# A change to a kernel

A Trainium2 kernel in raw Bass. Each change is traced through the code before it is run; then its result is given, and at the end why.

## The inputs

From the reference program:

~~~python
kernel_name = 'mk_gnn_ffn_d2_gnn_r16_6e0166'
~~~

The reference program's inputs, by name, type and shape:

~~~text
x: float32 [6250, 256]
src: int32 [100000]
dst: int32 [100000]
edge_attr_64: float32 [100000, 64]
edge_weight: float32 [100000]
L0_gnn_w_self: float32 [256, 256]
L0_gnn_w_neigh: float32 [256, 256]
L0_ffn_sW1: float32 [256, 256]
L0_ffn_sb1: float32 [256]
L0_ffn_sW2: float32 [256, 128]
L0_ffn_sb2: float32 [128]
L0_ffn_sW3: float32 [128, 256]
L0_ffn_sb3: float32 [256]
L0_ffn_eW1: float32 [4, 256, 128]
L0_ffn_eb1: float32 [4, 128]
L0_ffn_eW2: float32 [4, 128, 64]
L0_ffn_eb2: float32 [4, 64]
L0_ffn_eW3: float32 [4, 64, 256]
L0_ffn_eb3: float32 [4, 256]
L0_ffn_gW: float32 [256, 4]
L0_ffn_gb: float32 [4]
L1_gnn_u: float32 [64, 128]
L1_gnn_W1: float32 [448, 512]
L1_gnn_b1: float32 [512]
L1_gnn_W2: float32 [512, 256]
L1_gnn_b2: float32 [256]
L1_ffn_Wg: float32 [8, 256]
L1_ffn_bg: float32 [8]
L1_ffn_W1: float32 [8, 1024, 256]
L1_ffn_b1: float32 [8, 1024]
L1_ffn_W2: float32 [8, 256, 1024]
L1_ffn_b2: float32 [8, 256]
~~~

## The kernel

This version passes the check below. Parts that the changes do not touch are left out, as marked.

~~~python
import concourse.bass as bass
from concourse import mybir
from contextlib import ExitStack
P = 128
D = 256
N = 6250
NT = -(-N // P)
NP = NT * P
G = 7
NG = NT // G
E = 100000
RUN = 4
NC = -(-E // (P * RUN)) * RUN
EP = NC * P
PAD_KEY = NP
NB = NT + 1
RUNS = NC // RUN
SLOTS = 7
ITS = RUNS // SLOTS
assert ITS * SLOTS == RUNS
QC = 112
QJ = NC // QC
# ... lines 23 to 26 left out
assert QC * QJ == NC
# ... lines 28 to 30 left out
IJ = -(-NI4 // P)
AHEAD = 4
# ... lines 33 to 35 left out
assert NI4 % 8 == 0 and FIRST % 8 == 0
assert COUNT_ITS * SLOTS + 1 == NT + 1
assert COUNT_ITS * SLOTS + NT + 1 - SLOTS <= FIRST
assert RANKS * (NI4 - FIRST) // 8 >= NT + 1
EA = 64
ER = EA + 2
RING = 8
NX = 8
HX = 1024
NBLK = (2 * NP + NX * (P - 1)) // P
NBLK += NBLK % 2
SPARE = NBLK + 2 - 2 * NP // P
CAP = NP + P
ED = D + 1 + NX
assert NG % 2 == 1
LN_EPS = 1e-5
ROWS = 25
HALF_N = P * ROWS
f32 = mybir.dt.float32
i32 = mybir.dt.int32
bf16 = mybir.dt.bfloat16
ALU = mybir.AluOpType
ACT = mybir.ActivationFunctionType
AX = mybir.AxisListType
ds = bass.ds
class Chain:
    def __init__(self, engine, sem, base=0):
        self.engine, self.sem, self.base, self.n = engine, sem, base, 0
    def add(self, instruction):
        self.n += 1
        instruction.then_inc(self.sem, 1)
    def sync(self):
        self.engine.wait_ge(self.sem, self.base + self.n)
def wide(v, n):
    return v[:, :].unsqueeze(2).to_broadcast([P, G, n])
DENSE0_OWN = 59
XN_PARTS = (range(0, 4), range(4, G))
# ... lines 73 to 78 stand in the diff
    def sb(name, shape, dt=f32, scope=None):
        return (scope or ctx).enter_context(nc.sbuf_tensor(name, shape, dt))
    def sem(name):
        return ctx.enter_context(nc.semaphore(name))
    def dram(name, shape, dt=f32):
        return nc.dram_tensor(name, shape, dt, kind="Internal").ap()
    with ctx:
        xn_d = dram("xn_rows", [NP, D])
        edges_d = dram("sorted_edges", [EP, ER])
        item_d = dram("item_rows", [2, NI4 + P], i32)
        xd_d = dram("dispatched", [NX * CAP + SPARE * P, ED])
        hx_d = dram("hidden_parts", [NG * P, 4 * G * P])
        sum_d = dram("summed_rows", [NP + P, D])
        psum = ctx.enter_context(nc.psum_tensor("psum", [P, 8, 512], f32))
        ident = sb("ident", [P, P])
        iota_r = sb("iota_r", [P, P])
        upper = sb("upper", [P, P])
        ones = sb("ones", [P, P])
        xr = sb("xr", [P, NT, D])
        rstd = sb("rstd", [P, NT])
        nmr = sb("nmr", [P, NT])
        sd = sb("sd", [P, G])
        eps = sb("eps", [P, 1])
        early = ctx.enter_context(ExitStack())
        pos_i = sb("pos_i", [P, NC], i32, early)
        acc = sb("acc", [P, NB, D], f32, early)
        s_const = sem("constants")
        s_x = [sem(f"x_loaded{g}") for g in range(len(X_PARTS))]
        s_dst = sem("dst_loaded")
        s_src = sem("src_loaded")
        s_own = sem("vector_own")
        s_sgn = sem("source_counts")
        s_var = sem("variance_ready")
        s_sd = sem("deviation_ready")
        s_ln = sem("rstd_ready")
        s_xn = sem("xn_ready")
        s_xst = [sem(f"xn_stored{h}") for h in range(2)]
        s_cum = sem("counts_ready")
        s_off = sem("offsets_in_psum")
        s_cols = sem("source_rows_loaded")
        s_cols2 = sem("edge_rows_loaded")
        s_ef = sem("edge_rows_as_floats")
        s_et = sem("edge_rows_transposed")
        s_ec = sem("edge_columns_ready")
        s_tab = sem("tables_ready")
        s_tabT = sem("tables_in_rows")
        s_row = sem("rows_ready")
        s_rst = sem("item_tables_moved")
        s_sum2 = sem("counts_summed_up")
        s_z = sem("zero_ready")
        s_xdz = sem("dispatch_zeroed")
        s_turn = sem("turns")
        def alone(engine):
            engine.sem_inc(s_turn, 1)
        def normalise(dve, own, x, g, ln, s_var, s_sd, s_rstd):
            nc.vector.memset(ln["nil"][:, 2:3], 0.0)
            for k in range(G):
                own.add(nc.vector.bn_stats(ln["stats"][:, k, :], x[:, ds(g * G + k, 1), :].squeeze(1)))
            own.sync()
            nc.vector.memset(ln["nil"][:, 0:1], 0.0)
            for k in range(G):
                own.add(nc.vector.bn_aggr(ln["mv"][:, k, :], ln["stats"][:, k, :]))
            own.sync()
            nc.vector.memset(ln["nil"][:, 1:2], 0.0).then_inc(s_var, 1)
            dve.wait_ge(s_sd, g + 1)
            own.add(nc.vector.reciprocal(ln["rstd"][:, :], ln["sd"][:, :]))
            own.sync()
            nc.vector.scalar_tensor_tensor(ln["nmr"][:, :], ln["mv"][:, :, 0], -1.0, ln["rstd"][:, :],
                                           ALU.mult, ALU.mult).then_inc(s_rstd, 1)
        def top_two(own, gt, g1, rev, n):
            for v, o, eq, sc, key, src in (("v1", "o1", "eq", "sc", "k1", "g"), ("v2", "o2", "eq2", "sc2", "k2", "g2")):
                if src == "g2":
                    own.add(nc.vector.scalar_tensor_tensor(gt["g2"][:, :, :], gt["o1"][:, :, :], -1e30, gt["g"][:, :, :], ALU.mult, ALU.add))
                    own.sync()
                own.add(nc.vector.tensor_reduce(g1[v][:, :], gt[src][:, :, :], AX.X, ALU.max))
                own.sync()
                own.add(nc.vector.tensor_tensor(gt[eq][:, :, :], gt[src][:, :, :], wide(g1[v], n), ALU.is_equal))
                own.sync()
                own.add(nc.vector.tensor_tensor(gt[sc][:, :, :], gt[eq][:, :, :], rev[:, 0:n].unsqueeze(1).to_broadcast([P, G, n]), ALU.mult))
                own.sync()
                own.add(nc.vector.tensor_reduce(g1[key][:, :], gt[sc][:, :, :], AX.X, ALU.max))
                own.sync()
                own.add(nc.vector.tensor_tensor(gt[o][:, :, :], gt[sc][:, :, :], wide(g1[key], n), ALU.is_equal))
                own.sync()
        def two_weights(own, g1):
            own.add(nc.vector.tensor_scalar(g1["t"][:, :], g1["x"][:, :], 1.0, None, ALU.add))
            own.sync()
# ... lines 166 to 169 left out
        with ExitStack() as ph:
            it_src = sb("it_src", [P, NC], i32, ph)
            dst_c = sb("dst_c", [P, NC], f32, ph)
            w_c = sb("w_c", [P, NC], f32, ph)
# ... lines 174 to 183 left out
            dst_i = sb("dst_i", [P, NC], i32, ph)
            src_i = sb("src_i", [P, NC], i32, ph)
            dst_f = sb("dst_f", [P, NC], f32, ph)
            src_f = sb("src_f", [P, NC], f32, ph)
            junk = sb("junk", [P, NC], f32, ph)
            junk2 = sb("junk2", [P, NC], f32, ph)
# ... lines 190 to 218 left out
            zero = sb("zero", [P, ED], f32, ph)
            kb = sb("kb", [P, NC], f32, ph)
            halves = [j[:, :].bitcast(bf16).rearrange("p (h c) -> p h c", h=2) for j in (junk, junk2)]
            mask, rank, pos = junk, dst_f, sb("pos", [P, NC], f32, ph)
# ... lines 223 to 231 left out
            with nc.Block() as block:
                @block.sync
                def _(sp):
# ... lines 235 to 242 left out
                    for g in range(NG):
                        for h, tiles in enumerate(XN_PARTS):
                            sp.wait_ge(s_xn, g * G + tiles[-1] + 1)
                            first = (g * G + tiles[0]) * P
                            sp.dma_start(xn_d[first:first + len(tiles) * P, :].rearrange("(t p) d -> p t d", p=P),
# ... lines 248 to 250 left out
                    with sp.Fori(0, ITS) as it:
                        for u in range(SLOTS):
                            done = sp.value_load(row_i[0:1, 3, ds(it * SLOTS + u, 1)], min_val=1, max_val=NI4 + RING)
                            sp.wait_ge(s_mm, done)
                            sp.sem_inc(s_free0, 1)
                    sp.wait_ge(s_row, 2)
                    sp.dma_start(item_d.unsqueeze(0), row4_i[:, :, :]).then_inc(s_rst, 16)
                    sp.wait_ge(s_rst, 16)
                @block.gpsimd
                def _(pool):
                    own = Chain(pool, s_const)
                    own.add(pool.memset(ident[:, :], 0.0))
                    own.add(pool.memset(ones[:, :], 1.0))
                    own.add(pool.iota(iota_i[:, :], pattern=[[1, P]], base=0, channel_multiplier=0))
                    own.add(pool.iota(thr_i[:, :], pattern=[[P, NB + 2]], base=0, channel_multiplier=0))
                    own.add(pool.memset(eps[:, :], LN_EPS))
                    own.add(pool.iota(item_i[:, :], pattern=[[P, IJ]], base=0, channel_multiplier=1))
                    own.add(pool.iota(zero[:, D:D + 1].bitcast(i32), pattern=[[0, 1]], base=NP, channel_multiplier=1))
                    own.add(pool.iota(bnum_i[:, :], pattern=[[1, RANKS * (NI4 - FIRST) // RING]], base=0, channel_multiplier=0))
                    own.sync()
                    own.add(pool.affine_select(out=ident[:, :], in_=ident[:, :], compare_op=ALU.not_equal,
                                               fill=1.0, base=0, pattern=[[-1, P]], channel_multiplier=1))
                    own.add(pool.affine_select(out=upper[:, :], in_=ones[:, :], compare_op=ALU.is_gt,
                                               fill=0.0, base=0, pattern=[[1, P]], channel_multiplier=-1))
                    own.add(pool.memset(acc[:, :, :], 0.0))
                    for h in range(2):
                        pool.wait_ge(s_xst[h], 16 * NG)
                    with pool.Fori(0, ITS) as it:
                        for u in range(SLOTS):
                            if u in (0, IDX_PARTS[1]):
                                pool.wait_ge(s_idx, it * 2 + (u > 0) + 1)
                                alone(pool)
                            pool.wait_ge(s_free0, it * SLOTS + u + 1)
                            alone(pool)
                            for c in range(u * RUN, (u + 1) * RUN):
                                pool.indirect_dma_start(
                                    out=rows[:, c, :], out_offset=None, in_=xn_d,
                                    in_offset=bass.IndirectOffsetOnAxis(ap=idx[:, c:c + 1], axis=0)).then_inc(s_gat[u], 16)
                @block.scalar
                def _(act):
                    act.wait_ge(s_z, 2)
                    act.wait_ge(s_const, 7)
                    act.dma_start(xd_d[NX * CAP:NX * CAP + SPARE * P, :].rearrange("(r p) d -> p r d", p=P),
                                  zero[:, :].unsqueeze(1).to_broadcast([P, SPARE, ED])).then_inc(s_xdz, 16)
                    act.dma_start(sum_d[NP:NP + P, :], zero[:, 0:D]).then_inc(s_xdz, 16)
                    def deviation(g):
                        act.wait_ge(s_var, g + 1)
                        nc.scalar.activation(sd[:, :], mv[:, :, 1], ACT.Sqrt, bias=eps[:, :]).then_inc(s_sd, 1)
                    def normalised(g):
                        act.wait_ge(s_ln, g + 1)
                        for h, tiles in enumerate(XN_PARTS):
                            if g > 0:
                                act.wait_ge(s_xst[h], 16 * g)
                            for k in tiles:
                                t = g * G + k
                                nc.scalar.activation(xn_st[:, k, :], xr[:, t, :], ACT.Identity,
                                                     bias=nmr[:, t:t + 1], scale=rstd[:, t:t + 1]).then_inc(s_xn, 1)
                    deviation(0)
                    for g in range(NG - 1):
                        deviation(g + 1)
                        normalised(g)
                    normalised(NG - 1)
                    act.wait_ge(s_ec, 2)
                    def indices(part, first):
                        c0, c1 = IDX_PARTS[part] * RUN, IDX_PARTS[part + 1] * RUN
                        nc.scalar.activation(idx[:, c0:c1], it_src[:, ds(first + c0, c1 - c0)], ACT.Copy).then_inc(s_idx, 1)
                    for part in range(2):
                        indices(part, 0)
                    act.wait_ge(s_sgn, 1)
                    for b in range(HALF_B, NB):
                        act.wait_ge(s_sgn, max(b - HALF_B, 1))
                        nc.scalar.activation(halves[1][:, b % 2, :], dst_f[:, :], ACT.Sign, scale=-1.0, bias=thr_h[:, b:b + 1],
                                             accum_out=cum[:, 0, b + 1:b + 2]).then_inc(s_sgn, 1)
                    def source_count(b):
                        act.wait_ge(s_cnt2, b + 1)
                        alone(act)
                        nc.scalar.activation(junk2[:, :], src_f[:, :], ACT.Sign, scale=-1.0, bias=thr_h[:, ds(b, 1)],
                                             accum_out=cum[:, 1, ds(b + 1, 1)]).then_inc(s_cnt2, 1)
                    act.wait_ge(s_sgn, NB - HALF_B + 1)
                    source_count(0)
                    act.wait_ge(s_ec, 6)
                    def weigh(it, u):
                        act.wait_ge(s_gat[u], it * (16 * RUN) + 16 * RUN)
                        alone(act)
                        for c in range(RUN):
                            row = rows[:, u * RUN + c, :]
                            last = nc.scalar.activation(row, row, ACT.Copy, scale=w_c[:, ds((it * SLOTS + u) * RUN + c, 1)])
                        last.then_inc(s_got, 1)
                    with act.Fori(0, COUNT_ITS) as it:
                        for u in range(SLOTS):
                            weigh(it, u)
                            if u + 1 in IDX_PARTS:
                                indices(IDX_PARTS.index(u + 1) - 1, (it + 1) * (SLOTS * RUN))
                            source_count(it * SLOTS + u + 1)
                    with act.Fori(COUNT_ITS, ITS - 1) as it:
                        for u in range(SLOTS):
                            weigh(it, u)
                            if u + 1 in IDX_PARTS:
                                indices(IDX_PARTS.index(u + 1) - 1, (it + 1) * (SLOTS * RUN))
                    for u in range(SLOTS):
                        weigh(ITS - 1, u)
                    act.wait_ge(s_xdz, 32)
                @block.vector
                def _(dve):
                    own = Chain(dve, s_own)
                    dve.sem_inc(s_acc, RING)
                    nc.vector.memset(zero[:, 0:D], 0.0).then_inc(s_z, 1)
                    nc.vector.memset(zero[:, D + 1:ED], 0.0).then_inc(s_z, 1)
                    dve.wait_ge(s_const, 11)
                    own.add(nc.vector.tensor_copy(iota_r[:, :], iota_i[:, :]))
                    own.add(nc.vector.tensor_copy(thr[:, :], thr_i[:, 1:NB + 1]))
                    own.add(nc.vector.tensor_copy(item_f[:, :], item_i[:, :]))
                    own.add(nc.vector.tensor_copy(bnum[:, :], bnum_i[:, :]))
                    own.add(nc.vector.memset(cum[:, :, 0:1], 0.0))
                    own.add(nc.vector.memset(base[:, :], 0.0))
                    own.add(nc.vector.memset(pos[:, :], 0.0))
                    own.add(nc.vector.memset(row_i[:, :, NI4:NI4 + AHEAD], 1))
                    own.add(nc.vector.memset(row4_i[:, :, NI4:NI4 + P], 0))
                    own.add(nc.vector.memset(tile_b0[:, NI4:NI4 + AHEAD], 0.0))
                    own.add(nc.vector.tensor_scalar(thr_h[:, :], thr_i[:, 1:NB + 1], -0.5, None, ALU.add))
                    dve.wait_ge(s_dst, 16)
                    own.add(nc.vector.tensor_copy(dst_f[:, :], dst_i[:, :]))
                    dve.wait_ge(s_cols, 16)
                    nc.vector.tensor_copy(raw_f[:, 0, :, :], raw_i[:, 0, :, :]).then_inc(s_ef, 1)
                    own.sync()
                    dve.sem_inc(s_sgn, 1)
                    def columns(n, to):
                        for h, (j0, j1) in enumerate(COL_PARTS):
                            dve.wait_ge(s_et, 2 * n + h + 1)
                            here = psum[:, 2 * n + h, 0:(j1 - j0) * QC]
                            if n == 0:
                                last = nc.vector.tensor_scalar(to[:, j0 * QC:j1 * QC], here, float(NP - 1), None, ALU.min)
                            else:
                                last = nc.vector.tensor_copy(to[:, j0 * QC:j1 * QC], here)
                            last.then_inc(s_ec, 1)
                    for g in range(NG):
                        for n, (g0, g1) in enumerate(X_PARTS):
                            if g == g0:
                                dve.wait_ge(s_x[n], 16)
                        own.sync()
                        for k in range(G):
                            own.add(nc.vector.bn_stats(stats[:, k, :], xr[:, g * G + k, :]))
                        own.sync()
                        for k in range(G):
                            own.add(nc.vector.bn_aggr(mv[:, k, :], stats[:, k, :]))
# ... lines 396 to 409 left out
                    for b in range(HALF_B):
                        if b >= 2:
                            dve.wait_ge(s_own, own.n - 1)
# ... lines 413 to 451 left out
                    own.add(nc.vector.tensor_scalar(upper_half, upper_half, float(NC), 0.5, ALU.add, ALU.mult))
# ... lines 453 to 485 left out
                    def table(row, at):
                        return nc.values_load_multi_w_load_instructions(
                            row_i[0:1, row, ds(at, AHEAD)], [mybir.EngineType.DVE], min_val=row, max_val=NB - 1 if row == 0 else RUNS,
                            skip_runtime_bounds_check_because="tiles and runs are clamped to the last")[1]
                    def onehots(i, u, run):
                        dve.wait_ge(s_mm, i + 1)
                        alone(dve)
# ... lines 493 to 495 left out
                    def products(first, half):
                        tiles = table(0, first + half * AHEAD)
                        runs = table(1, first + half * AHEAD + AHEAD)
                        for k in range(AHEAD):
                            u = half * AHEAD + k
                            onehots(first + u + AHEAD, (u + AHEAD) % RING, runs[k])
                            dve.wait_ge(s_mm, first + u + RING + 1)
                            dve.wait_ge(s_acc, first + u + RING)
# ... lines 504 to 508 left out
                    with dve.Fori(0, FIRST // RING) as it:
# ... lines 510 to 513 left out
                    own.add(nc.vector.tensor_scalar(cum[:, 1, 1:NB + 1], cum[:, 1, 1:NB + 1], float(NC), 0.5, ALU.add, ALU.mult))
# ... lines 515 to 531 left out
                    with dve.Fori(FIRST // RING, NI4 // RING) as it:
                        def ranks(r):
                            n = (it - FIRST // RING) * RANKS + r
                            dve.wait_ge(s_rank, n * 3 + 1)
                            alone(dve)
                            nc.vector.tensor_scalar(mask[:, :], kb[:, :], bnum[:, ds(n, 1)], None, ALU.is_equal).then_inc(s_rank, 1)
                            dve.wait_ge(s_rank, n * 3 + 2)
                            alone(dve)
# ... lines 540 to 542 left out
                            alone(dve)
# ... lines 544 to 550 left out
                    nc.vector.tensor_copy(pos_i[:, :], pos[:, :]).then_inc(s_rank, 1)
                @block.tensor
                def _(pe):
# ... lines 554 to 569 left out
                    def in_rows(bank, kinds):
                        for n, k in enumerate(kinds):
                            for j in range(IJ):
                                at = (n * IJ + j) * P
                                last = nc.tensor.matmul(psum[0:1, bank, at:at + P], tab[:, k, j:j + 1], ident[:, :], start=True, stop=True)
# ... lines 575 to 581 left out
                    def products(it):
                        for half in range(2):
                            at = it * RING + half * AHEAD
                            slots = nc.values_load_multi_w_load_instructions(
                                row_i[0:1, 2, ds(at, AHEAD)], [mybir.EngineType.PE], min_val=0, max_val=(SLOTS - 1) * RUN,
                                skip_runtime_bounds_check_because="a slot is a run's number modulo SLOTS")[1]
                            for k in range(AHEAD):
# ... lines 589 to 591 left out
                                run = pe.value_load(row_i[0:1, 1, ds(at + k, 1)], min_val=1, max_val=RUNS)
                                pe.wait_ge(s_got, run)
                                alone(pe)
# ... lines 595 to 598 left out
                    with pe.Fori(0, FIRST // RING) as it:
# ... lines 600 to 606 left out
                    with pe.Fori(FIRST // RING, NI4 // RING) as it:
# ... lines 608 to 617 left out
        with ExitStack() as ph3:
            stage = sb("stage", [P, 2, SC, ER], f32, ph3)
            sidx = sb("sidx", [P, 2, SC], i32, ph3)
            src3 = sb("src3", [P, NC], i32, ph3)
            w_self = sb("w_self", [P, 2, D], f32, ph3)
            w_neigh = sb("w_neigh", [P, 2, D], f32, ph3)
            w1 = sb("w1", [P, 2, 6, P], f32, ph3)
            b1 = sb("b1", [P, 6], f32, ph3)
            w2s = sb("w2s", [P, 2, P], f32, ph3)
            w2e = sb("w2e", [P, 4, P // 2], f32, ph3)
            b2 = sb("b2", [P, 3], f32, ph3)
            w3 = sb("w3", [P, 3, D], f32, ph3)
            b3 = sb("b3", [5, D], f32, ph3)
            gw = sb("gw", [P, 2, 4], f32, ph3)
            gb = sb("gb", [1, 4], f32, ph3)
            pair = sb("pair", [4, 2, P], f32, ph3)
            rev = sb("rev", [P, 8], f32, ph3)
            rev_i = sb("rev_i", [P, 8], i32, ph3)
            xs = sb("xs", [P, G, 2 * D], f32, ph3)
            tT = sb("tT", [P, 2, 4, P], f32, ph3)
            sq = sb("sq", [P, D], f32, ph3)
            ss = sb("ss", [P, G], f32, ph3)
            nrm = sb("nrm", [P, G], f32, ph3)
            rn = sb("rn", [P, G], f32, ph3)
            ln = {n: sb("ln_" + n, s, f32, ph3) for n, s in
                  (("stats", [P, G, 6]), ("mv", [P, G, 2]), ("sd", [P, G]), ("rstd", [P, G]), ("nmr", [P, G]), ("nil", [P, 4]))}
            yT = sb("yT", [P, 2, G * P], f32, ph3)
            h1 = sb("h1", [P, 6, G * P], f32, ph3)
            h2 = sb("h2", [P, 3, G * P], f32, ph3)
            gt = {n: sb("gt_" + n, [P, G, 4], f32, ph3) for n in ("l", "e", "g", "eq", "sc", "o1", "g2", "eq2", "sc2", "o2")}
            g1 = {n: sb("g1_" + n, [P, G], f32, ph3) for n in ("m", "s", "r", "v1", "k1", "v2", "k2", "d", "x", "t", "w1", "w2")}
            cf = sb("cf", [P, G, 5], f32, ph3)
            cfT = sb("cfT", [5, G * P], f32, ph3)
            gw1 = sb("gw1", [P, 2, 4, P], f32, ph3)
            s_w3 = sem("weights")
            s_att = [sem(f"attributes_loaded{h}") for h in range(2)]
            s_side = sem("scatter_sides_ready")
            s_own3 = sem("l0_vector_own")
            s_sca = [sem(f"scattered{h}") for h in range(2)]
            s_c3 = sem("l0_constants")
            s_a = sem("l0_normalised")
            s_t1 = sem("l0_transposed")
            s_t1c = sem("l0_columns")
            s_gnn = sem("l0_gnn_products")
            s_ss = sem("l0_squares")
            s_nrm = sem("l0_norms")
            s_v3 = sem("l0_variance")
            s_sd3 = sem("l0_deviation")
            s_ln3 = sem("l0_rstd")
            s_y = sem("l0_ffn_rows")
            s_t2 = sem("l0_ffn_transposed")
            s_yT = sem("l0_ffn_columns")
            s_h1 = sem("l0_hidden1_products")
            s_h1c = sem("l0_hidden1")
            s_h2 = sem("l0_hidden2_products")
            s_h2c = sem("l0_hidden2")
            s_lg = sem("l0_logits")
            s_mx = sem("l0_shifted")
            s_ex = sem("l0_exponentials")
            s_df = sem("l0_gate_gap")
            s_ex2 = sem("l0_gate_ratio")
            s_cf = sem("l0_coefficients")
            s_cT = sem("l0_coefficients_transposed")
            s_cTc = sem("l0_coefficient_columns")
            s_gbr = sem("l0_gates_spread")
            s_h2g = sem("l0_hidden2_gated")
            s_y3 = sem("l0_ffn_products")
            s_x2 = sem("l0_rows_done")
            with nc.Block() as block:
                @block.sync
                def _(sp):
                    attr = a["attr"].rearrange("(p c) f -> p c f", p=P)
                    for h in range(2):
                        sp.dma_start(stage[:, h, :, :], attr[:, h * SC:(h + 1) * SC, :]).then_inc(s_att[h], 16)
                    sp.dma_start(src3[:, :], a["src"].rearrange("(p c) -> p c", p=P)).then_inc(s_src, 16)
                    for dst, src in (
                        (gw1[:, :, :, :], a["g_W1"][0:D, :].rearrange("(c p) (m n) -> p c m n", p=P, n=P)),
                        (w_self[:, :, :], a["w_self"].rearrange("(c p) n -> p c n", p=P)),
                        (w_neigh[:, :, :], a["w_neigh"].rearrange("(c p) n -> p c n", p=P)),
                        (w1[:, :, 0:2, :], a["sW1"].rearrange("(c p) (m n) -> p c m n", p=P, n=P)),
                        (w2s[:, :, :], a["sW2"].rearrange("(c p) n -> p c n", p=P)),
                        (w2e[:, :, :], a["eW2"].rearrange("e p n -> p e n")),
                        (w3[:, 0, :], a["sW3"]),
                        (w3[:, 1:3, :], a["eW3"].rearrange("(q e) k n -> (e k) q n", q=2)),
                        (b3[0:4, :], a["eb3"]),
                        (b3[4:5, :], a["sb3"].unsqueeze(0)),
                        (gw[:, :, :], a["gW"].rearrange("(c p) n -> p c n", p=P)),
                        (gb[:, :], a["gb"].unsqueeze(0)),
                        (b1[:, 0:2], a["sb1"].rearrange("(m p) -> p m", p=P)),
                        (b1[:, 2:6], a["eb1"].rearrange("e p -> p e")),
                        (b2[:, 0:1], a["sb2"].unsqueeze(1)),
                        (b2[:, 1:3], a["eb2"].rearrange("(q e) k -> (e k) q", q=2)),
                    ):
                        with nc.allow_non_contiguous_dma(reason="a few hundred biases"):
                            sp.dma_start(dst, src).then_inc(s_w3, 16)
                    for c in range(2):
                        sp.dma_start(w1[:, c, 2:6, :], a["eW1"][:, c * P:(c + 1) * P, :].rearrange("e p n -> p e n")).then_inc(s_w3, 16)
                    with sp.Fori(0, NC // SC // 2 - 1) as it:
                        for h in range(2):
                            sp.wait_ge(s_sca[h], (it + 1) * (16 * SC))
                            sp.dma_start(stage[:, h, :, :], attr[:, ds((it + 1) * (2 * SC) + h * SC, SC), :]).then_inc(s_att[h], 16)
                @block.gpsimd
                def _(pool):
                    own = Chain(pool, s_c3)
                    own.add(pool.iota(rev_i[:, :], pattern=[[-1, 8]], base=8, channel_multiplier=0))
                    own.add(pool.memset(pair[:, :, :], 0.0))
                    own.add(pool.memset(cf[:, :, 4:5], 1.0))
                    own.sync()
                    for m in range(4):
                        own.add(pool.affine_select(out=pair[:, m // 2, m % 2 * (P // 2):(m % 2 + 1) * (P // 2)],
                                                   in_=pair[:, m // 2, m % 2 * (P // 2):(m % 2 + 1) * (P // 2)],
                                                   compare_op=ALU.not_equal, fill=1.0, base=-m,
                                                   pattern=[[0, P // 2]], channel_multiplier=1))
                    own.sync()
                    pool.wait_ge(s_src, 32)
                    with pool.Fori(0, NC // SC // 2) as it:
                        for h in range(2):
                            pool.wait_ge(s_att[h], it * 16 + 16)
                            alone(pool)
                            at = ds(it * (2 * SC) + h * SC, SC)
                            pool.tensor_copy(sidx[:, h, :], pos_i[:, at]).then_inc(s_side, 1)
                            pool.tensor_copy(stage[:, h, :, EA + 1], src3[:, at]).then_inc(s_side, 1)
# ... lines 740 to 745 stand in the diff
                    for h in range(2):
                        pool.wait_ge(s_sca[h], 16 * SC * (NC // SC // 2))
                @block.scalar
                def _(act):
                    act.wait_ge(s_w3, 16 * 18)
                    act.wait_ge(s_c3, 7)
                    act.sem_inc(s_t2, 1)
                    act.sem_inc(s_hx, 1)
                    act.sem_inc(s_ss, 1)
                    with act.Fori(0, NG) as g:
                        act.wait_ge(s_t2, g * G + 1)
                        alone(act)
                        for k in range(G):
                            t = g * G + k
                            nc.scalar.activation(xs[:, k, 0:D], xr[:, ds(t, 1), :].squeeze(1), ACT.Identity,
                                                 bias=nmr[:, ds(t, 1)], scale=rstd[:, ds(t, 1)])
                            nc.scalar.activation(xs[:, k, D:2 * D], acc[:, ds(t, 1), :].squeeze(1), ACT.Copy).then_inc(s_a, 1)
                        for k in range(G):
                            act.wait_ge(s_gnn, g * G + min(k | 1, G - 1) + 1)
                            act.wait_ge(s_ss, g * G + k + 1)
                            nc.scalar.activation(sq[:, :], psum[:, k // 2, k % 2 * D:(k % 2 + 1) * D], ACT.Square,
                                                 accum_out=ss[:, k:k + 1]).then_inc(s_ss, 1)
                        act.wait_ge(s_ss, g * G + G + 1)
                        nc.scalar.activation(nrm[:, :], ss[:, :], ACT.Sqrt).then_inc(s_nrm, 1)
                        act.wait_ge(s_v3, g + 1)
                        nc.scalar.activation(ln["sd"][:, :], ln["mv"][:, :, 1], ACT.Sqrt, bias=eps[:, :]).then_inc(s_sd3, 1)
                        act.wait_ge(s_ln3, g + 1)
                        alone(act)
                        for k in range(G):
                            nc.scalar.activation(xs[:, k, 0:D], xr[:, ds(g * G + k, 1), :].squeeze(1), ACT.Identity,
                                                 bias=ln["nmr"][:, k:k + 1], scale=ln["rstd"][:, k:k + 1]).then_inc(s_y, 1)
                        act.wait_ge(s_mx, g + 1)
                        nc.scalar.activation(gt["e"][:, :, :], gt["l"][:, :, :], ACT.Exp).then_inc(s_ex, 1)
                        act.wait_ge(s_hx, g * 16 + 1)
                        for n in range(12):
                            m, (c0, c1) = n // 2, HALVES[n % 2]
                            act.wait_ge(s_h1, g * 12 + n + 1)
                            nc.scalar.activation(h1[:, m, c0:c1], psum[:, 4 + n % 4, 0:c1 - c0], ACT.Relu,
                                                 bias=b1[:, m:m + 1]).then_inc(s_h1c, 1)
# ... lines 785 to 794 left out
                        alone(act)
# ... lines 796 to 806 left out
                def _(pe):
# ... lines 808 to 811 left out
                    with pe.Fori(0, NG) as g:
# ... lines 813 to 903 left out
                def _(dve):
                    dve.wait_ge(s_c3, 7)
                    nc.vector.tensor_copy(rev[:, :], rev_i[:, :]).then_inc(s_own3, 1)
                    with dve.Fori(0, NG) as g:
# ... lines 908 to 966 left out
                        assert own.n == DENSE0_OWN, own.n
# ... lines 968 to 981 left out
        with ExitStack() as ph4:
            aggT = sb("aggT", [EA + 1, NB, P], f32, ph4)
# ... lines 984 to 990 left out
            with ExitStack() as ph5:
# ... lines 992 to 996 left out
                with nc.Block() as block:
                    @block.sync
                    def _(sp):
# ... lines 1000 to 1002 left out
                        with sp.Fori(0, NI4 // STEP4) as it:
                            for half in range(2):
                                runs = nc.values_load_multi_w_load_instructions(
                                    items4[1:2, ds(it * STEP4 + half * RING, RING)], [mybir.EngineType.SP], min_val=0, max_val=NC // RUN - 1,
                                    skip_runtime_bounds_check_because="a run's number is clamped to the last")[1]
                                for k in range(RING):
                                    u = half * RING + k
                                    sp.wait_ge(s_prd, it * STEP4 + u + 1)
                                    sp.dma_start(rows4[:, u, :, :], edges_d[ds(runs[k] * (P * RUN), P * RUN), :].rearrange(
                                        "(p c) f -> p c f", c=RUN)).then_inc(s_row4[u], 16)
                        for u in range(HALF4):
                            sp.wait_ge(s_prd, NI4 + u + 1)
                            sp.dma_start(rows4[:, u, :, :], edges_d[EP - P * RUN:EP, :].rearrange("(p c) f -> p c f", c=RUN)).then_inc(s_row4[u], 16)
                    @block.tensor
                    def _(pe):
                        pe.sem_inc(s_prd, STEP4)
                        with pe.Fori(0, NI4 // STEP4) as it:
                            for u in range(STEP4):
                                pe.wait_ge(s_one, it * STEP4 + u + 1)
                                pe.wait_ge(s_add, it * STEP4 + u + 1)
                                for c in range(RUN):
                                    last = nc.tensor.matmul(psum[0:EA + 1, u % RING, 0:P], rows4[:, u, c, 0:EA + 1], hot4[:, u % RING, c, :],
# ... lines 1025 to 1027 left out
                        for b in range(NB):
                            last = nc.tensor.matmul(psum[:, 0, b:b + 1], aggT[EA:EA + 1, b, :], ones[EA:EA + 1, 0:1], start=True, stop=True)
                        last.then_inc(s_deg, 1)
                    @block.vector
                    def _(dve):
# ... lines 1033 to 1038 left out
                        def onehots(it, u):
                            dve.wait_ge(s_row4[u], it * 16 + 16)
                            dve.wait_ge(s_prd, STEP4 - RING + it * STEP4 + u + 1)
                            alone(dve)
                            nc.vector.scalar_tensor_tensor(
                                hot4[:, u % RING, :, :], iota_r[:, :].unsqueeze(1).to_broadcast([P, RUN, P]), tile_b[:, ds(it * STEP4 + u, 1)],
                                rows4[:, u, :, EA + 1:EA + 2].to_broadcast([P, RUN, P]), ALU.add, ALU.is_equal).then_inc(s_one, 1)
                        for u in range(HALF4):
                            onehots(0, u)
                        with dve.Fori(0, NI4 // STEP4) as it:
                            for quarter in range(4):
                                tiles = nc.values_load_multi_w_load_instructions(
                                    items4[0:1, ds(it * STEP4 + quarter * HALF4, HALF4)], [mybir.EngineType.DVE], min_val=0, max_val=NB - 1,
                                    skip_runtime_bounds_check_because="a tile's number is a count of at most NB - 1 buckets")[1]
                                for k in range(HALF4):
# ... lines 1054 to 1061 left out
                                    nc.vector.tensor_tensor(there, there, psum[0:EA + 1, u % RING, 0:P], ALU.add).then_inc(s_add, 1)
# ... lines 1063 to 1066 left out
            with ExitStack() as ph6:
                gw1e = sb("gw1e", [EA, 4, P], f32, ph6)
# ... lines 1069 to 1078 left out
                xs6 = sb("xs6", [P, 2, G, ED], f32, ph6)
# ... lines 1080 to 1112 left out
                with nc.Block() as block:
                    @block.sync
                    def _(sp):
                        with nc.allow_non_contiguous_dma(reason="a few hundred biases"):
                            for dst, src in (
                                (gw1e[:, :, :], a["g_W1"][D:D + EA, :].rearrange("p (m n) -> p m n", n=P)),
                                (gw1u, a["g_W1"][D + EA:D + EA + P, :].rearrange("p (m n) -> p m n", n=P)),
# ... lines 1120 to 1143 left out
                    def _(pool):
# ... lines 1145 to 1153 left out
                        def dispatch(g):
                            pool.wait_ge(s_pl7, g + 1)
                            for k in range(G):
                                for n in range(2):
                                    pool.indirect_dma_start(
                                        out=xd_d, out_offset=bass.IndirectOffsetOnAxis(ap=id6[:, g % 2, n, k:k + 1], axis=0),
                                        in_=xs6[:, g % 2, k, :], in_offset=None).then_inc(s_dp[k], 16)
# ... lines 1161 to 1212 left out
                    def _(pe):
# ... lines 1214 to 1217 left out
                        def hidden(g):
                            for n, (c0, c1) in enumerate(HALVES):
                                pe.wait_ge(s_a5, NG * G + g * G + c1 // P)
                                nc.tensor.matmul(psum[0:EA, n, 0:c1 - c0], ones[:, 0:EA], spread[:, c0 // P:c1 // P, :].rearrange("p k n -> p (k n)"),
                                                 start=True, stop=True).then_inc(s_t5, 1)
                            pe.wait_ge(s_tc5, NG * G + g * 2 + 2)
                            for n in range(8):
# ... lines 1225 to 1227 left out
                                mean = aggT[0:EA, ds(g * G + c0 // P, (c1 - c0) // P), :].rearrange("p k n -> p (k n)")
# ... lines 1229 to 1269 left out
                    def _(dve):
# ... lines 1271 to 1277 left out
                        def node_columns(g):
                            for n, (c0, c1) in enumerate(HALVES):
                                dve.wait_ge(s_t5, NG * G + g * 2 + n + 1)
                                mean = aggT[0:EA, ds(g * G + c0 // P, (c1 - c0) // P), :]
                                nc.vector.tensor_tensor(mean, mean, psum[0:EA, n, 0:c1 - c0].rearrange("p (k n) -> p k n", n=P), ALU.mult).then_inc(s_tc5, 1)
# ... lines 1283 to 1299 left out
                        def gates(own, g):
# ... lines 1301 to 1314 left out
                            own.add(nc.vector.tensor_tensor(xs6[:, g % 2, :, D + 1:ED], gt5["sc"][:, :, :], gt5["sc2"][:, :, :], ALU.add))
# ... lines 1316 to 1352 left out
        with ExitStack() as ph7:
# ... lines 1354 to 1357 left out
            with ExitStack() as ph8:
                zero8 = sb("zero8", [P, ED], f32, ph8)
# ... lines 1360 to 1372 left out
                with nc.Block() as block:
# ... lines 1374 to 1379 left out
                    def _(dve):
                        own = Chain(dve, s_own4, 4)
                        nc.vector.memset(zero8[:, 0:D], 0.0).then_inc(s_n7, 1)
                        nc.vector.memset(zero8[:, D + 1:ED], 0.0).then_inc(s_n7, 1)
# ... lines 1384 to 1416 left out
                    def _(pool):
# ... lines 1418 to 1423 left out
                        for e in range(NX):
                            pool.indirect_dma_start(out=xd_d, out_offset=bass.IndirectOffsetOnAxis(ap=pad_i[:, e:e + 1], axis=0),
                                                    in_=zero8[:, :], in_offset=None).then_inc(s_pad, 16)
                        pool.wait_ge(s_pad, 16 * NX)
            with ExitStack() as ph9:
                xb = sb("xb", [P, 2, ED], f32, ph9)
# ... lines 1430 to 1451 left out
                with nc.Block() as block:
                    @block.sync
                    def _(sp):
                        for u in range(2):
                            first = sp.value_load(rtab[0:1, u:u + 1], min_val=0, max_val=NX * CAP + (SPARE - 1) * P)
                            sp.dma_start(xb[:, u, :], xd_d[ds(first, P), :]).then_inc(s_in[u], 16)
                        with sp.Fori(0, NBLK // 2) as it:
                            for u in range(2):
                                first = sp.value_load(rtab[0:1, ds(it * 2 + u + 2, 1)], min_val=0, max_val=NX * CAP + (SPARE - 1) * P)
                                sp.wait_ge(s_xc, it * 2 + u + 1)
                                sp.dma_start(xb[:, u, :], xd_d[ds(first, P), :]).then_inc(s_in[u], 16)
# ... lines 1463 to 1466 left out
                    def _(pool):
                        def tokens(j, u):
                            pool.wait_ge(s_xc, j + 1)
                            alone(pool)
# ... lines 1471 to 1473 left out
                        with pool.Fori(0, NBLK // 2) as it:
                            for u in range(2):
                                j = it * 2 + u
                                pool.wait_ge(s_yw, j + 1)
                                alone(pool)
                                pool.indirect_dma_start(
                                    out=sum_d, out_offset=bass.IndirectOffsetOnAxis(ap=meta[:, u, 0:1].bitcast(i32), axis=0),
                                    in_=yb[:, u, :], in_offset=None, compute_op=ALU.add).then_inc(s_yo, 16)
# ... lines 1482 to 1484 left out
                    def _(pe):
# ... lines 1486 to 1507 left out
                        with pe.Fori(0, NBLK // 2) as it:
# ... lines 1509 to 1527 left out
                    def _(act):
# ... lines 1529 to 1533 left out
                        with act.Fori(0, NBLK // 2) as it:
                            for u in range(2):
# ... lines 1536 to 1539 left out
                                alone(act)
# ... lines 1541 to 1547 left out
                                alone(act)
# ... lines 1549 to 1553 left out
                    def _(dve):
                        def columns(j, u):
                            dve.wait_ge(s_xt, j + 1)
                            if not isinstance(j, int):
                                dve.wait_ge(s_meta, j - 1)
                                alone(dve)
                            nc.vector.tensor_copy(early[:, u, :], xb[:, u, D:ED])
# ... lines 1561 to 1567 left out
                        with dve.Fori(0, NBLK // 2) as it:
                            for u in range(2):
# ... lines 1570 to 1573 left out
                                alone(dve)
# ... lines 1575 to 1582 left out
def kernel(**inputs):
# ... lines 1584 to 1588 left out
    arrays = {
# ... lines 1590 to 1593 left out
        "attr": _np.pad(_np.pad(given["edge_attr_64"], ((0, EP - E), (0, 0))), ((0, 0), (0, ER - EA)), constant_values=1.0),
# ... lines 1595 to 1616 left out
~~~

## The check

Each version is built for the chip and then run in the instruction-level simulator with its race detector on. The run must end, and the outputs must be finite and agree with the reference within bounds. A version can fail by a data race, a semaphore race, a deadlock, NaN or inf, wrong values, a read of memory that it has not written, or a refusal by the build. The simulator fills memory that was never written with NaN and refuses most reads of bytes that still belong to an earlier tile.

## Change 1, to the kernel above

~~~diff
--- before.py
+++ after.py
@@ -73,6 +73,7 @@
 assert NB % 5 == 0
 HALVES = ((0, 4 * P), (4 * P, G * P))
 SC = 28
+FLIGHT = 3
 assert NC % (2 * SC) == 0
 def build(nc, a, out):
     ctx = ExitStack()
@@ -740,6 +741,9 @@
                             pool.wait_ge(s_side, it * 4 + 2 * h + 2)
                             alone(pool)
                             for c in range(SC):
+                                if c >= FLIGHT:
+                                    pool.wait_ge(s_sca[h], it * (16 * SC) + 16 * (c - FLIGHT + 1))
+                                    alone(pool)
                                 pool.indirect_dma_start(
                                     out=edges_d, out_offset=bass.IndirectOffsetOnAxis(ap=sidx[:, h, c:c + 1], axis=0),
                                     in_=stage[:, h, c, :], in_offset=None).then_inc(s_sca[h], 16)
~~~

### Trace

1. The diff has two hunks.
 - Hunk 1 adds the constant `FLIGHT = 3` at module level. It touches no buffer.
 - Hunk 2 sits in the Pool scatter loop. For `c >= FLIGHT` it adds `pool.wait_ge(s_sca[h], it * (16 * SC) + 16 * (c - FLIGHT + 1))` and `alone(pool)` before each `indirect_dma_start` to `edges_d`. It touches `s_sca[0]`, `s_sca[1]` and `s_turn`. No tile, bank, shape or index changes.

2. The constants come first. `NC = -(-100000 // 512) * 4 = 784` and `SC = 28`, so `NC // SC // 2 = 14` trips of two halves. Each half issues 28 scatters, and each scatter does `.then_inc(s_sca[h], 16)`. One half adds 448 per trip, and the final value is 6272. `FLIGHT` has a definition before its use, and no printed line uses that name otherwise.

3. Can the new wait hang?
 - Trip 0, c = 3: the wait is for 0 + 16·1 = 16. Scatters 0, 1 and 2 are already issued and will bring 48.
 - Trip 0, c = 27: the wait is for 16·25 = 400, with 27 scatters issued, worth 432.
 - Trip 7, c = 10: the wait is for 3136 + 128 = 3264, with 3136 + 160 = 3296 issued.
 - Trip 13, c = 27: the wait is for 5824 + 400 = 6224, with 6256 issued.

 Every target is below what Pool itself has issued, so no wait depends on a later instruction. A deadlock is ruled out.

4. Does the new wait disturb other waiters on `s_sca[h]`? SP waits for `(it + 1) * (16 * SC)`, which is 448 after trip 0. That is the total of everything issued on that half until SP reloads `stage[:, h]`. Pool waits for that reload through `s_att[h]` at `it * 16 + 16`, and only then starts the half's next 28. At SP's target all 28 scatters have delivered all 16 increments and nothing else is in flight on that semaphore. Pool's last wait, 16·28·14 = 6272, is also a full total. The old waits each have exactly one set of increments that can meet them.

5. Can the new wait be met by only one set? At trip 0, c = 3, three DMAs are in flight on the single semaphore `s_sca[0]`: c = 0, 1 and 2. None of them was waited for, since the new line is skipped for c < 3. The wait needs 16 out of a possible 48. The Trainium skill's DMA page says a DMA's 16 comes as +1 writes from engines that finish independently. It also says that two DMAs in flight sharing a semaphore can satisfy a wait before the earlier one has landed. Eight increments from scatter 0, five from scatter 1 and three from scatter 2 reach 16 with scatter 0 unfinished.

6. Does issue order on the Pool queue close that question? The same page says that DMAs through the same engine are not ordered in completion, and that nothing orders DMAs across the 16 engines. All the scatters come from Pool, so only issue order holds. At c = 4 the wait is for 32 while scatters 0 to 3 may all be unfinished, with 64 possible. In the middle, at trip 7 and c = 10, the wait is for 3264: the base 3136 is settled by the earlier full wait through `s_att`, and 128 of a possible 160 must come from ten scatters. The last case, 400 of 432, is just as ambiguous. So 25 waits per half and trip, 700 in all, can be met by different increments.

7. Does `alone(pool)` order anything here? It is `engine.sem_inc(s_turn, 1)`, executed by Pool after the wait. It does not wait for any DMA, so it does not separate the increments of `s_sca[h]`. The ambiguity stays open.

8. Is there a data fault besides this? The new wait guards no buffer. `stage` and `sidx` are still reused only behind SP's full-total wait and the `s_att` and `s_side` waits. The scatters write rows of `edges_d` chosen by `pos_i`, as before, and extra waiting only delays them. The final values are therefore unaffected. A wait takes no operand in SBUF or PSUM, and its loop-register form is the same kind as `it * 16 + 16`, so no hardware operand rule comes into play.

9. Weighing: hang, memory and value faults are closed by steps 3, 4 and 8. What remains is the partial-count wait on a semaphore shared by several in-flight scatters. It is present on every schedule from c = 3 of the first trip. Other printed loads in flight use one semaphore per slot (`s_row4[u]`, `s_in[u]`) or a full total, which this wait does not. The forecast is that the race detector reports a semaphore race on `s_sca[0]` at the first new wait.

Verdict before the run: it fails with a semaphore race (chance of passing: 10 in 100).

### Result

The version failed with a semaphore race.

~~~text
SemaphoreRace: Pool (I-3338) waits for semaphore $158 scattered0 >= 16, which can be met by Pool (I-3326) (incremented it to 16) and also by Pool (I-3332) (incremented it to 48): on hardware the wait may pass after either.
~~~

## Trying a fix

Step 5 found this: I-3326 (to 16) and I-3332 (to 48) are scatters of the first three on `scattered0`, any of which can feed `>= 16`. The repair needs full totals: waiting for `16 * c` at every `FLIGHT`-th scatter keeps the cap without new semaphores.

~~~diff
--- before.py
+++ after.py
@@ -742,6 +742,6 @@
                             alone(pool)
                             for c in range(SC):
-                                if c >= FLIGHT:
-                                    pool.wait_ge(s_sca[h], it * (16 * SC) + 16 * (c - FLIGHT + 1))
+                                if c > 0 and c % FLIGHT == 0:
+                                    pool.wait_ge(s_sca[h], it * (16 * SC) + 16 * c)
                                     alone(pool)
                                 pool.indirect_dma_start(
~~~

At c = 3, 6, up to 27 the target equals everything issued on `s_sca[h]`, so every increment is counted and later ones are issued after the wait. At most three scatters of a half stay in flight, and the targets, 6256 at the highest, are all reachable. SP's totals of 448 per trip are unchanged. The small risk is a second fault hidden later in the run, since the first one stopped it at trip 0. Chance of passing: 93 in 100.

The patched version passed the check.

The run confirms that the batch wait passes the check with correct values; the patched version was not run on a chip. It cures the ambiguous wait but adds more order than a limit of three needs. The scatter at c = 3 now waits for c = 1 and 2 as well as c = 0, so the rolling overlap becomes batches that drain in full. No other printed place needs the same mend.

## Why change 1 failed

A wait for a count is safe when each increment that it did not count is ordered after the wait or after the increments that it counted. Increments of scatters already in flight are ordered after neither. This is the rule that the checker applies. The Trainium skill's DMA page gives the hardware ground. Before the change, only full totals were awaited on `s_sca[h]`.

On a chip the printed code shows no harm (not run). The added wait guards no buffer, and `stage` reuse and the end of the block still wait for full totals. An early pass only means that c = 0 may still be in flight, while at most 48 increments remain outstanding.

The trace in hindsight. The forecast was right. Steps 5 and 6 decided it, and both hold. The counts also hold: 448 per half and trip, 3264 against 3296 issued in the middle, 6224 against 6256 at the last wait, and 25 × 28 = 700 waits. Step 8's claim that the scatters' data are safe rests on the printed full-total waits. The failing run stopped at the race and did not test it. The patched version, which keeps those waits, passed with correct values.

To carry over. When a change adds a wait to limit how many DMAs are in flight, check that each increment which the target does not count is ordered after the wait or after the increments that it counts. A target equal to the full count of everything issued on that semaphore so far does this when all later increments are issued after the wait. So does one semaphore per DMA in flight, awaited before its next use.
